# A change to a kernel

A Trainium2 kernel in Tile for eight cores. Each change is traced through the code before it is run; then its result is given, and at the end why.

## The inputs

From the reference program:

~~~python
kernel_name = 'mk_cond_seq_d1_seqx_r2_8215a7'
~~~

The reference program's inputs, by name, type and shape, before any split over the cores:

~~~text
x: bfloat16 [4, 1024, 512]
cond_1024: bfloat16 [4, 512]
L0_cond_g1: bfloat16 [1]
L0_cond_g2: bfloat16 [1]
L0_cond_gq: bfloat16 [1]
L0_cond_gk: bfloat16 [1]
L0_cond_Wqkv: bfloat16 [1536, 512]
L0_cond_bqkv: bfloat16 [1536]
L0_cond_Wproj: bfloat16 [512, 512]
L0_cond_bproj: bfloat16 [512]
L0_cond_Wfc1: bfloat16 [2048, 512]
L0_cond_bfc1: bfloat16 [2048]
L0_cond_Wfc2: bfloat16 [512, 2048]
L0_cond_bfc2: bfloat16 [512]
L0_cond_Wada: bfloat16 [3072, 512]
L0_cond_bada: bfloat16 [3072]
~~~

## The kernel

This version passes the check below.

~~~python
from contextlib import ExitStack
import concourse.bass as bass
import concourse.tile as tile
from concourse import mybir
from concourse.libnrt import (
    get_dma_mask_from_physical,
    logical_to_physical_core_id,
    PhysicalAddress,
)
from concourse.masks import make_identity
BF = mybir.dt.bfloat16
F32 = mybir.dt.float32
AF = mybir.ActivationFunctionType
ALU = mybir.AluOpType
I32 = mybir.dt.int32
ET = mybir.EngineType
D = 512
HD = 32
DM = 2048
T = 1024
CH = 256
NCH = 2
GROUPS = [list(range(8))]
def input_shard_spec() -> dict[str, tuple]:
    eight = ("core_a", "core_b", "hbm")
    return {"L0_cond_Wfc1": (eight, None), "L0_cond_Wfc2": (None, eight)}
def _bits(mask):
    return bin(mask).count("1")
def kernel(tc: tile.TileContext, ins: dict, outs: list) -> None:
    nc = tc.nc
    out = outs[0]
    x = ins["x"]
    cond = ins["cond_1024"]
    W = {k[len("L0_cond_"):]: v for k, v in ins.items() if k.startswith("L0_cond_")}
    pid = nc.partition_id()
    hh = pid % 2
    bb = pid // 2
    consts = tc.sbuf_pool(name="consts", bufs=1)
    sb = tc.sbuf_pool(name="sb", bufs=2)
    ps_sc = tc.psum_pool(name="ps_sc", bufs=2)
    ps_av = tc.psum_pool(name="ps_av", bufs=1)
    ps_m = tc.psum_pool(name="ps_m", bufs=2)
    with consts as cp, sb as sp, ps_sc as psc, ps_av as pav, ps_m as pm, nc.allow_low_precision(
        reason="bf16 storage"
    ):
        out_own = cp.tile([128, 4, D], BF, name="out_own")
        out_all = cp.tile([128, 8, 4, D], BF, name="out_all")
        w1T = cp.tile([128, 8, 4, 256], BF, name="w1T")
        w2T = cp.tile([128, 8, 2, D], BF, name="w2T")
        o_recv = [cp.tile([128, 2, CH], BF, name=f"o_recv{c}") for c in range(NCH)]
        o_send = [cp.tile([128, 2, CH], BF, name=f"o_send{c}") for c in range(NCH)]
        _body(tc, nc, locals())
def _body(tc, nc, env):
    g = dict(env)
    (cp, sp, psc, pav, pm) = (g["cp"], g["sp"], g["psc"], g["pav"], g["pm"])
    x, cond, W, out = g["x"], g["cond"], g["W"], g["out"]
    pid, hh, bb = g["pid"], g["hh"], g["bb"]
    w1T, w2T, o_recv, o_send, out_own, out_all = (
        g["w1T"], g["w2T"], g["o_recv"], g["o_send"], g["out_own"], g["out_all"])
    stack = ExitStack()
    stack2 = ExitStack()
    cc = stack.enter_context(tc.collective(
        replica_groups=GROUPS, shared_outs=[w1T[:], w2T[:]] + [t[:] for t in o_recv],
        sems=2 + NCH))
    w_sem, ex_sem = cc.sems[:2], cc.sems[2:2 + NCH]
    warm = cp.tile([128, 8], F32, name="warm")
    nc.vector.memset(warm[:], 0.0)
    nc.scalar.activation(warm[:], warm[:], AF.Tanh)
    c_b = cp.tile([128, D], BF, name="c_b")
    nc.sync.dma_start(out=c_b[:], in_=cond[bass.ds(bb, 1), :].broadcast_to([128, D]))
    vec = cp.tile([128, 128], BF, name="vec")
    nc.vector.memset(vec[:], 0.0)
    gsc = cp.tile([1, 4], BF, name="gsc")
    xv = x.rearrange("b (h t) d -> (b h) t d", h=2)
    xn = [cp.tile([128, 4, D], BF, name=f"xn{i}") for i in range(2)]
    for i in range(2):
        nc.sync.dma_start(
            out=xn[0][:, 2 * i:2 * i + 2, :],
            in_=xv[bass.ds(pid, 1), 256 * i:256 * i + 256].rearrange("o (n p) d -> p (o n) d", p=128))
    wada = [cp.tile([128, 8, D], BF, name="wada0"), cp.tile([128, 16, D], BF, name="wada1")]
    wadv = W["Wada"].rearrange("(t p) d -> p t d", p=128)
    nc.scalar.dma_start(out=wada[0][:, 4:8, :], in_=wadv[:, 4:8, :])
    nc.scalar.dma_start(out=wada[0][:, 0:4, :], in_=wadv[:, 0:4, :])
    nc.sync.dma_start(
        out=xn[1][:],
        in_=xv[bass.ds(bb * 2 + 1 - hh, 1)].rearrange("o (n p) d -> p (o n) d", p=128))
    wq = cp.tile([128, 6, D], BF, name="wq")
    wqv = W["Wqkv"].rearrange("(s h t p) d -> s h p t d", s=3, h=2, p=128)
    R_BADA, R_BQ, R_BPROJ, R_B1, R_B2 = 16, 40, 44, 48, 64
    rowsv = lambda a: a.rearrange("(t p) -> t p", p=128)
    bqv = W["bqkv"].rearrange("(s h t p) -> s h t p", s=3, h=2, p=128)
    ident = cp.tile([128, 128], BF, name="ident")
    make_identity(nc, ident[:])
    nc.gpsimd.dma_start(out=vec[R_BADA:R_BADA + 24, :], in_=rowsv(W["bada"]))
    for i, k in enumerate(("g1", "g2", "gq", "gk")):
        nc.gpsimd.dma_start(out=gsc[0:1, i:i + 1], in_=W[k].rearrange("(o a) -> o a", o=1))
    nc.gpsimd.dma_start(out=vec[R_BPROJ:R_BPROJ + 4, :], in_=rowsv(W["bproj"]))
    nc.gpsimd.dma_start(out=vec[R_B1:R_B1 + 16, :], in_=rowsv(W["bfc1"]))
    nc.gpsimd.dma_start(out=vec[R_B2:R_B2 + 4, :], in_=rowsv(W["bfc2"]))
    for s in range(2):
        nc.scalar.dma_start(
            out=vec[R_BQ + 2 * s:R_BQ + 2 * s + 2, :],
            in_=bqv[s][bass.ds(hh, 1)].rearrange("o t p -> (o t) p"))
    for s in (1, 0, 2):
        nc.sync.dma_start(
            out=wq[:, 2 * s:2 * s + 2, :],
            in_=wqv[s][bass.ds(hh, 1)].rearrange("o p t d -> p (o t) d"))
    bv_b = cp.tile([128, 256], BF, name="bv_b")
    nc.scalar.dma_start(
        out=bv_b[:],
        in_=bqv[2][bass.ds(hh, 1)].rearrange("o t p -> o (t p)").broadcast_to([128, 256]))
    w1n = cp.tile([128, 2, D], BF, name="w1n")
    w2n = cp.tile([128, 4, 256], BF, name="w2n")
    nc.sync.dma_start(out=w1n[:], in_=W["Wfc1"].rearrange("(t p) d -> p t d", p=128))
    nc.sync.dma_start(out=w2n[:], in_=W["Wfc2"].rearrange("(t p) f -> p t f", p=128))
    nc.sync.dma_start(out=wada[1][:], in_=wadv[:, 8:24, :])
    wpn = cp.tile([128, 4, D], BF, name="wpn")
    wpv = W["Wproj"].rearrange("(t p) (h i) -> h p t i", p=128, h=2)
    nc.sync.dma_start(
        out=wpn[:, :, 0:256], in_=wpv[bass.ds(hh, 1)].rearrange("o p t i -> p (o t) i"))
    nc.sync.dma_start(
        out=wpn[:, :, 256:512], in_=wpv[bass.ds(1 - hh, 1)].rearrange("o p t i -> p (o t) i"))
    ones = cp.tile([128, 128], BF, name="ones")
    nc.vector.memset(ones[:], 1.0)
    blk = cp.tile([128, 4], BF, name="blk")
    nc.vector.memset(blk[:], 0.0)
    for r in range(4):
        nc.vector.memset(blk[32 * r:32 * r + 32, r:r + 1], 1.0)
    mhalf = cp.tile([128, 64], F32, name="mhalf")
    nc.vector.memset(mhalf[:], -0.5)
    wz = cp.tile([128, 512], BF, name="wz")
    nc.vector.memset(wz[:], 0.0)
    wps = pav.tile([128, 512], F32, name="wps", tag="po")
    for i in range(44):
        nc.tensor.matmul(wps[:], wz[:, 0:128], wz[:], start=True, stop=True)
    def big_ps(name, shape, dt):
        return psc.tile(shape, dt, name=name, tag="sc")
    def mis_ps(name, shape, dt):
        return pm.tile(shape, dt, name=name, tag="m")
    sil = cp.tile([128, D], F32, name="sil")
    nc.scalar.activation(sil[:], c_b[:], AF.Tanh, scale=0.5)
    nc.scalar.preload_act_table(AF.Sqrt)
    nc.vector.tensor_scalar(sil[:], sil[:], 0.5, 0.5, ALU.mult, ALU.add)
    nc.vector.tensor_tensor(sil[:], sil[:], c_b[:], ALU.mult)
    ada = cp.tile([128, 24], F32, name="ada")
    def ada_rows(js):
        for j in js:
            jk = sp.tile([128, D], BF, name="jk")
            w = wada[0][:, j, :] if j < 8 else wada[1][:, j - 8, :]
            nc.vector.scalar_tensor_tensor(
                jk[:], w, 1.0, sil[:], ALU.mult, ALU.mult, accum_out=ada[:, j:j + 1])
    ssx = cp.tile([128, 8], F32, name="ssx")
    rsx = cp.tile([128, 8], F32, name="rsx")
    dg = cp.tile([128, 8, 128], BF, name="dg")
    for h in range(2):
        sl = slice(4 * h, 4 * h + 4)
        for i in range(4 * h, 4 * h + 4):
            junk = sp.tile([128, D], BF, name="junk")
            nc.scalar.activation(
                junk[:], xn[i // 4][:, i % 4, :], AF.Square, accum_out=ssx[:, i:i + 1])
        nc.scalar.activation(rsx[:, sl], ssx[:, sl], AF.Sqrt)
        nc.vector.tensor_scalar(rsx[:, sl], rsx[:, sl], 1e-12, None, ALU.max)
        nc.vector.reciprocal(rsx[:, sl], rsx[:, sl])
        for i in range(4 * h, 4 * h + 4):
            nc.vector.tensor_scalar(dg[:, i, :], ident[:], rsx[:, i:i + 1], None, ALU.mult)
    pv = mis_ps("pv", [128, 128], BF)
    nc.tensor.transpose(pv[:], vec[:], ident[:])
    vT = cp.tile([128, 128], F32, name="vT")
    nc.vector.tensor_copy(vT[:], pv[:])
    pg = mis_ps("pg", [128, 4], F32)
    nc.tensor.matmul(pg[:], ones[0:1, :], gsc[0:1, :], start=True, stop=True)
    gS = cp.tile([128, 4], F32, name="gS")
    nc.vector.tensor_copy(gS[:], pg[:])
    c_k = cp.tile([128, 1], F32, name="c_k")
    nc.vector.tensor_scalar(
        c_k[:], gS[:, 2:3], gS[:, 3:4], float(HD) ** 0.5, ALU.mult, ALU.mult)
    rD = float(D) ** 0.5
    sc1 = cp.tile([128, 4], F32, name="sc1")
    sc2 = cp.tile([128, 4], F32, name="sc2")
    def scales(s_t, off, gi):
        nc.vector.tensor_scalar(s_t[:], ada[:, off:off + 4], 1.0, rD, ALU.add, ALU.mult)
        nc.vector.tensor_scalar(s_t[:], s_t[:], gS[:, gi:gi + 1], None, ALU.mult)
    ada_rows((4, 5, 6, 7, 0, 1, 2, 3))
    nc.vector.tensor_tensor(ada[:, 0:8], ada[:, 0:8], vT[:, R_BADA:R_BADA + 8], ALU.add)
    scales(sc1, 4, 0)
    sh1 = ada[:, 0:4]
    wqT = cp.tile([128, 4, 768], BF, name="wqT")
    for dt in range(4):
        pt = mis_ps("pt_wq", [128, 768], BF)
        for j in (2, 3, 0, 1, 4, 5):
            nc.tensor.transpose(
                pt[:, 128 * j:128 * j + 128], wq[:, j, dt * 128:dt * 128 + 128], ident[:])
        if dt % 2 == 0:
            nc.vector.tensor_copy(wqT[:, dt, :], pt[:])
        else:
            nc.scalar.copy(wqT[:, dt, :], pt[:])
    hT = cp.tile([128, 4, T], BF, name="hT")
    for h in range(2):
        for d2 in range(2):
            pt = big_ps("pt_h", [128, 2, 512], F32)
            for e in range(2):
                dt = 2 * d2 + e
                for i in range(4):
                    nc.tensor.matmul(
                        pt[:, e, i * 128:i * 128 + 128], xn[h][:, i, dt * 128:dt * 128 + 128],
                        dg[:, 4 * h + i, :], start=True, stop=True)
                if dt % 2 == 0:
                    nc.vector.tensor_scalar(
                        hT[:, dt, h * 512:h * 512 + 512], pt[:, e], sc1[:, dt:dt + 1],
                        sh1[:, dt:dt + 1], ALU.mult, ALU.add)
                else:
                    nc.scalar.activation(
                        hT[:, dt, h * 512:h * 512 + 512], pt[:, e], AF.Identity,
                        bias=sh1[:, dt:dt + 1], scale=sc1[:, dt:dt + 1])
    qkT = {}
    raw = {}
    sqs = {}
    pool_ins = []
    rnbs = {}
    v_sb = cp.tile([128, 8, 256], BF, name="v_sb")
    def rsqrt(dst, src, w):
        t = sp.tile([128, 64], F32, name="nt")[:, 0:w]
        nc.vector.tensor_scalar(
            t.bitcast(I32), src.bitcast(I32), 1, None, ALU.logical_shift_right)
        nc.vector.tensor_scalar(
            dst.bitcast(I32), t.bitcast(I32), -1, 0x5F3759DF, ALU.mult, ALU.add)
        for _ in range(3):
            nc.vector.tensor_tensor(t, dst, dst, ALU.mult)
            nc.vector.scalar_tensor_tensor(t, t, -0.5, src, ALU.mult, ALU.mult)
            nc.vector.scalar_tensor_tensor(dst, t, 1.5, dst, ALU.add, ALU.mult)
    def qk_mm(gr, s, h, mk):
        if h == 0:
            raw[s, gr] = cp.tile([128, T], BF, name=f"raw{s}{gr}", tag=f"raw{s}")
        pq = mk("pq", [128, 512], F32)
        for dt in range(4):
            nc.tensor.matmul(
                pq[:], wqT[:, dt, 256 * s + 128 * gr:256 * s + 128 * gr + 128],
                hT[:, dt, h * 512:h * 512 + 512], start=dt == 0, stop=dt == 3)
        bcol = vT[:, R_BQ + 2 * s + gr:R_BQ + 2 * s + gr + 1]
        sq = sp.tile([128, 512], BF, name="sq", bufs=4)
        rsl = raw[s, gr][:, h * 512:h * 512 + 512]
        if gr == 0:
            nc.scalar.activation(sq[:], pq[:], AF.Square, bias=bcol)
        nc.vector.tensor_scalar(rsl, pq[:], bcol, None, ALU.add)
        if gr == 1:
            pool_ins.append(nc.gpsimd.tensor_tensor(sq[:], rsl, rsl, ALU.mult))
        sqs[s, gr, h] = sq
    def qk_ss(gr):
        pss = mis_ps("pss", [128, 2, 8, 4], F32)
        for s in (1, 0):
            for i in range(8):
                nc.tensor.matmul(
                    pss[:, s, i, :], sqs[s, gr, i // 4][:, (i % 4) * 128:(i % 4) * 128 + 128],
                    blk[:], start=True, stop=True)
        ssq = cp.tile([128, 64], F32, name="ssq", tag="ssq")
        rn = cp.tile([128, 64], F32, name="rn", tag="rn")
        pssf = pss[:].rearrange("p s a b -> p (s a b)")
        if gr == 0:
            nc.scalar.activation(rn[:], pssf, AF.Sqrt)
            nc.vector.tensor_scalar(rn[:], rn[:], 1e-12, None, ALU.max)
            nc.vector.reciprocal(rn[:], rn[:])
        else:
            nc.vector.tensor_scalar(ssq[:], pssf, 1e-24, None, ALU.max)
            rsqrt(rn[:], ssq[:], 64)
        rnb = cp.tile([128, 2, 8, 4, HD], BF, name=f"rnb{gr}", tag="rnb")
        for s in (1, 0):
            dst = rnb[:, s].rearrange("p a b e -> p (a b) e")
            src = rn[:, 32 * s:32 * s + 32].unsqueeze(2).broadcast_to([128, 32, HD])
            if gr == 0 and s == 0:
                nc.scalar.copy(dst, src)
            else:
                nc.vector.tensor_copy(dst, src)
        rnbs[gr] = rnb
        for s in (0, 1):
            qkT[s, gr] = cp.tile([128, T], BF, name=f"qkT{s}{gr}")
    def qk_norm(gr, s, part, mk):
        tiles = [4 * part + i for i in range(4)] if s == 1 else [
            2 * part, 2 * part + 1, 4 + 2 * part, 5 + 2 * part]
        pb = mk("pb", [128, 2, 256], F32)
        for i, t in enumerate(tiles):
            nc.tensor.matmul(
                pb[:, i // 2, (i % 2) * 128:(i % 2) * 128 + 128],
                rnbs[gr][:, s, t].rearrange("p a e -> p (a e)"), ident[:], start=True, stop=True)
        view = lambda a: (
            a[:, part * 512:part * 512 + 512].rearrange("p (s t) -> p s t", s=2) if s == 1 else
            a[:].rearrange("p (s t) -> p s t", s=2)[:, :, part * CH:(part + 1) * CH])
        rsl, osl = view(raw[s, gr]), view(qkT[s, gr])
        if s == 1:
            return nc.vector.scalar_tensor_tensor(osl, rsl, c_k[:], pb[:], ALU.mult, ALU.mult)
        return nc.vector.tensor_tensor(osl, rsl, pb[:], ALU.mult)
    def v_part(i):
        pvv = mis_ps("pvv", [128, 2, 256], F32)
        for u in range(2):
            kt = 2 * i + u
            for dt in range(4):
                nc.tensor.matmul(
                    pvv[:, u, :], hT[:, dt, kt * 128:kt * 128 + 128], wqT[:, dt, 512:768],
                    start=dt == 0, stop=dt == 3 and i > 1)
            if i < 2:
                nc.tensor.matmul(
                    pvv[:, u, :], ones[0:1, :], bv_b[0:1, :], start=False, stop=True)
        if i < 2:
            nc.scalar.copy(v_sb[:, 2 * i:2 * i + 2, :], pvv[:])
        else:
            nc.vector.tensor_tensor(
                v_sb[:, 2 * i:2 * i + 2, :], pvv[:],
                bv_b[:].unsqueeze(1).broadcast_to([128, 2, 256]), ALU.add)
    incs = []
    def share(i):
        pt = mis_ps("pt_ws", [128, 1024], BF)
        for e in range(8):
            src = (w1n[:, e % 2, (e // 2) * 128:(e // 2) * 128 + 128] if i == 0 else
                   w2n[:, e % 4, (e // 4) * 128:(e // 4) * 128 + 128])
            nc.tensor.transpose(pt[:, e * 128:e * 128 + 128], src, ident[:])
        ws = cp.tile([128, 1024], BF, name=f"ws{i}")
        nc.vector.tensor_copy(ws[:], pt[:])
        dst = (w1T, w2T)[i]
        incs.append(cc.remote_dma_broadcast_einops(
            dst[:].rearrange("p r a b -> p r (a b)"), ws[:],
            remote_sem=w_sem[i], repeat="R p f -> S p R f"))
    pts = {}
    acc = {}
    oos = {}
    def scores(n):
        c, gr, kt = n // 16, n // 8 % 2, n % 8
        qT = qkT[0, gr][:].rearrange("p (s t) -> p s t", s=2)[:, :, c * CH:(c + 1) * CH]
        kT = qkT[1, gr]
        scs = []
        for u in range(2):
            sc = big_ps("sc", [128, 2, 2, CH], F32)
            for w in range(2):
                r = 2 * u + w
                nc.tensor.matmul(
                    sc[:, w], kT[32 * r:32 * r + 32, kt * 128:kt * 128 + 128],
                    qT[32 * r:32 * r + 32], start=True, stop=True)
            scs.append(sc)
        return scs
    def av(n):
        c, gr, kt = n // 16, n // 8 % 2, n % 8
        if kt == 0:
            acc[0] = pav.tile([128, 2, CH], F32, name="po")
            acc[1] = pav.tile([128, 2, CH], F32, name="psu")
        po, psu = acc[0], acc[1]
        for r in range(4):
            nc.tensor.matmul(
                po[32 * r:32 * r + 32], v_sb[:, kt, gr * 128 + 32 * r:gr * 128 + 32 * r + 32],
                pts[n, r // 2][:, r % 2], start=kt == 0, stop=kt == 7,
                tile_position=(0, 32 * r))
        for r in range(4):
            nc.tensor.matmul(
                psu[32 * r:32 * r + 32], ones[:, 0:32],
                pts[n, r // 2][:, r % 2], start=kt == 0, stop=kt == 7,
                tile_position=(0, 32 * r))
        if kt == 7:
            rs = sp.tile([128, 2, CH], F32, name="rs")
            nc.scalar.activation(rs[:], psu[:], AF.Ln)
            nc.scalar.activation(rs[:], rs[:], AF.Exp, scale=-1.0)
            nc.vector.tensor_tensor(o_send[c][:, gr, :], po[:, 1, :], rs[:, 1, :], ALU.mult)
            oo = cp.tile([128, CH], BF, name=f"oo{c}{gr}")
            nc.vector.tensor_tensor(oo[:], po[:, 0, :], rs[:, 0, :], ALU.mult)
            oos[c, gr] = oo
    def step(n):
        if n < 32:
            scs = scores(n)
            for u in range(2):
                pts[n, u] = sp.tile([128, 2, 2, CH], BF, name="pt", bufs=6)
            nc.scalar.activation(pts[n, 0][:], scs[0][:], AF.Exp)
        if n > 0:
            av(n - 1)
        if n < 32:
            nc.scalar.activation(pts[n, 1][:], scs[1][:], AF.Exp)
    def send(c):
        for arm in tc.SwitchCoreId([mybir.EngineType.Pool], n=128):
            pa_ = PhysicalAddress.from_phys(int(arm) ^ 1)
            mask = get_dma_mask_from_physical(int(arm), int(arm) ^ 1)
            cc.remote_dma(
                o_recv[c][:], o_send[c][:], remote_sem=ex_sem[c], pid=pa_.pnc,
                routing_id=pa_.rid, dma_engine_mask=mask)
    def recv(c):
        cc.wait_inc(ex_sem[c], 16, acquire=[o_recv[c][:]])
    gb1 = cp.tile([128, 4], F32, name="gb1")
    gb2 = cp.tile([128, 4], F32, name="gb2")
    gm2b = cp.tile([128, D], F32, name="gm2b")
    sh2 = ada[:, 12:16]
    gm1 = ada[:, 8:12]
    gm2 = ada[:, 20:24]
    def ada_bias(a, b):
        nc.vector.tensor_tensor(ada[:, a:b], ada[:, a:b], vT[:, R_BADA + a:R_BADA + b], ALU.add)
    def late_ada():
        ada_bias(12, 24)
        scales(sc2, 16, 1)
        nc.vector.tensor_tensor(gb2[:], gm2, vT[:, R_B2:R_B2 + 4], ALU.mult)
        gmb = cp.tile([128, 4], BF, name="gmb")
        nc.vector.tensor_copy(gmb[:], gm2)
        pb = mis_ps("pgm", [128, D], F32)
        for t in range(4):
            nc.tensor.matmul(
                pb[:, t * 128:t * 128 + 128], gmb[:, t:t + 1].broadcast_to([128, 128]), ident[:],
                start=True, stop=True)
        nc.vector.tensor_copy(gm2b[:], pb[:])
    wpT = cp.tile([128, 4, D], BF, name="wpT", tag="wq")
    xTb = cp.tile([128, 4, 512], BF, name="xTb", tag="xn1")
    def wp_part(it):
        pt = mis_ps("pt_wp", [128, 2, 512], BF)
        for e in range(2):
            for o in range(4):
                nc.tensor.transpose(
                    pt[:, e, o * 128:o * 128 + 128],
                    wpn[:, o, (2 * it + e) * 128:(2 * it + e) * 128 + 128], ident[:])
        return nc.vector.tensor_copy(wpT[:, 2 * it:2 * it + 2, :], pt[:])
    def x_part(dt):
        pt = mis_ps("pt_x", [128, 512], BF)
        for i in range(4):
            nc.tensor.transpose(
                pt[:, i * 128:i * 128 + 128], xn[0][:, i, dt * 128:dt * 128 + 128], ident[:])
        return nc.vector.tensor_scalar(xTb[:, dt, :], pt[:], gb1[:, dt:dt + 1], None, ALU.add)
    x2s, h2s, gls, us = {}, {}, {}, {}
    def proj(c, o, mk):
        rhs = [oos[c, 0][:], oos[c, 1][:], o_recv[c][:, 0, :], o_recv[c][:, 1, :]]
        if o == 0:
            x2s[c] = cp.tile([128, 4, CH], BF, name=f"x2{c}")
            x2s[c, 1] = cp.tile([128, 4, CH], BF, name=f"sq2{c}", tag="sq2")
        x2, sq2 = x2s[c], x2s[c, 1]
        pp = mk("pp", [128, CH], F32)
        for i in range(4):
            nc.tensor.matmul(
                pp[:], wpT[:, i, o * 128:o * 128 + 128], rhs[i], start=i == 0, stop=i == 3)
        nc.vector.scalar_tensor_tensor(
            x2[:, o, :], pp[:], gm1[:, o:o + 1], xTb[:, o, c * CH:c * CH + CH],
            ALU.mult, ALU.add)
        if c == 0:
            nc.gpsimd.tensor_tensor(sq2[:, o, :], x2[:, o, :], x2[:, o, :], ALU.mult)
        else:
            nc.scalar.activation(sq2[:, o, :], x2[:, o, :], AF.Square)
    rn2b = {}
    def norm2a(c, mk):
        sq2 = x2s[c, 1]
        p2 = mk("p2", [128, 2], F32)
        for i in range(2):
            for dt in range(4):
                nc.tensor.matmul(
                    p2[:, i:i + 1], sq2[:, dt, i * 128:i * 128 + 128], ones[:, 0:1],
                    start=dt == 0, stop=dt == 3)
        ss2 = cp.tile([128, 2], F32, name=f"ss2{c}")
        nc.vector.tensor_scalar(ss2[:], p2[:], 1e-24, None, ALU.max)
        rn2 = cp.tile([128, 2], F32, name=f"rn2{c}")
        rsqrt(rn2[:], ss2[:], 2)
        rn2b[c] = cp.tile([128, 2], BF, name=f"rn2b{c}")
        nc.vector.tensor_copy(rn2b[c][:], rn2[:])
    def norm2b(c, mk):
        x2 = x2s[c]
        pb2 = mk("pb2", [128, CH], F32)
        for i in range(2):
            nc.tensor.matmul(
                pb2[:, i * 128:i * 128 + 128], rn2b[c][:, i:i + 1].broadcast_to([128, 128]),
                ident[:], start=True, stop=True)
        h2 = cp.tile([128, 4, CH], BF, name=f"h2{c}", tag="h2")
        h2s[c] = h2
        for dt in range(4):
            nc.vector.scalar_tensor_tensor(
                h2[:, dt, :], x2[:, dt, :], sc2[:, dt:dt + 1], pb2[:], ALU.mult, ALU.mult)
            nc.vector.tensor_scalar(h2[:, dt, :], h2[:, dt, :], sh2[:, dt:dt + 1], None, ALU.add)
        for dt in range(4):
            nc.gpsimd.tensor_scalar(x2[:, dt, :], x2[:, dt, :], gb2[:, dt:dt + 1], None, ALU.add)
        if c == 0:
            ugl = cp.tile([128, 2, 16, CH], BF, name=f"ugl{c}", tag="wada1")
            us[c], gls[c] = ugl[:, 0], ugl[:, 1]
        else:
            gls[c] = cp.tile([128, 16, CH], BF, name=f"gl{c}", tag="wada0")[:]
    def fc1(c, f2, mk):
        pf = mk("pf", [128, 2, CH], F32)
        for f in (2 * f2, 2 * f2 + 1):
            for dt in range(4):
                nc.tensor.matmul(
                    pf[:, f % 2, :], w1T[:, f // 2, dt, (f % 2) * 128:(f % 2) * 128 + 128],
                    h2s[c][:, dt, :], start=dt == 0, stop=dt == 3)
            if c == 1:
                nc.scalar.activation(
                    gls[c][:, f, :], pf[:, f % 2, :], AF.Gelu_apprx_tanh,
                    bias=vT[:, R_B1 + f:R_B1 + f + 1])
        if c == 0:
            f = 2 * f2
            nc.vector.tensor_tensor(
                us[c][:, f:f + 2, :], pf[:],
                vT[:, R_B1 + f:R_B1 + f + 2].unsqueeze(2).broadcast_to([128, 2, CH]), ALU.add)
    def gelu(c):
        for q in range(4):
            nc.scalar.activation(
                gls[c][:, 4 * q:4 * q + 4, :], us[c][:, 4 * q:4 * q + 4, :], AF.Gelu_apprx_tanh)
    def fc2(c, i, mk):
        px = mis_ps("px", [128, D], BF)
        for dt in range(4):
            nc.tensor.transpose(
                px[:, dt * 128:dt * 128 + 128], x2s[c][:, dt, i * 128:i * 128 + 128], ident[:])
        pz = mk("pz", [128, D], F32)
        for f in range(16):
            nc.tensor.matmul(
                pz[:], gls[c][:, f, i * 128:i * 128 + 128], w2T[:, f // 2, f % 2, :],
                start=f == 0, stop=f == 15)
        zg = sp.tile([128, D], F32, name="zg")
        nc.vector.tensor_tensor(zg[:], pz[:], gm2b[:], ALU.mult)
        nc.vector.tensor_tensor(out_own[:, 2 * c + i, :], zg[:], px[:], ALU.add)
    outv = out.rearrange("b (h n p) d -> p (b h) n d", h=2, p=128)
    def gather(c, t0, nt, cc):
        out_sem = cc.sems
        sl = slice(t0, t0 + nt)
        for arm in tc.SwitchCoreId([mybir.EngineType.Pool], n=512):
            rank = arm.logical % 8
            me = int(arm) % 128
            dst = logical_to_physical_core_id(arm.logical - rank, arm.node_id_4)
            if rank:
                pa_ = PhysicalAddress.from_phys(dst, node_id=arm.node_id_4)
                cc.remote_dma(
                    out_all[:, rank, sl, :], out_own[:, sl, :], remote_sem=out_sem[c],
                    pid=pa_.pnc, routing_id=pa_.rid,
                    dma_engine_mask=get_dma_mask_from_physical(me, dst))
            else:
                n = sum(
                    _bits(get_dma_mask_from_physical(
                        logical_to_physical_core_id(arm.logical + r, arm.node_id_4), me))
                    for r in range(1, 8))
                cc.wait_inc(out_sem[c], n, acquire=[out_all[:]])
        nc.sync.dma_start(out=outv[:, 0, sl, :], in_=out_own[:, sl, :])
        for t in range(t0, t0 + nt):
            for i in range(2):
                rr = slice(1 + 4 * i, 5 + 3 * i)
                eng = nc.sync if c == 0 else (nc.sync, nc.scalar)[i]
                eng.dma_start(out=outv[:, rr, t, :], in_=out_all[:, rr, t, :])
    def memsets():
        with tc.issue_after(pool_ins[-1].ins):
            for r in range(1, 8):
                nc.gpsimd.memset(out_all[:, r], 0.0)
    def fill_gen():
        for s_ in (1, 0):
            for h in range(2):
                qk_mm(1, s_, h, mis_ps)
                yield 1.05
            if s_ == 1:
                v_part(2)
                yield 1.05
        qk_ss(1)
        yield 0.4
        v_part(3)
        yield 1.05
        share(0)
        yield 0.55
        for a, b in ((0, 0), (1, 0), (1, 1), (0, 1)):
            last = qk_norm(1, a, b, mis_ps)
            yield 0.27
        share(1)
        yield 0.55
        memsets()
        with tc.issue_after(last.ins):
            ada_rows(range(8, 12))
            ada_bias(8, 12)
            nc.vector.tensor_tensor(gb1[:], gm1, vT[:, R_BPROJ:R_BPROJ + 4], ALU.mult)
        for k in range(6):
            ins_ = wp_part(k) if k < 2 else x_part(k - 2)
            with tc.issue_after(ins_.ins):
                ada_rows((12 + 2 * k, 13 + 2 * k))
            yield 0.55 if k < 2 else 0.28
        late_ada()
        yield 0.3
        yield None
        for o in range(4):
            proj(0, o, mis_ps)
            yield 0.53
        yield 0.3
        norm2a(0, mis_ps)
        yield 0.3
        yield 0.7
        norm2b(0, mis_ps)
        yield 0.8
        yield 0.8
        for f2 in range(8):
            fc1(0, f2, mis_ps)
            yield 1.05
        yield None
    fg = fill_gen()
    credit = [0.0]
    def fill(us_):
        credit[0] += us_
        while credit[0] > 0:
            d = next(fg)
            if d is None:
                return False
            credit[0] -= d
        return True
    man = stack2.enter_context(tc.manual_schedule(engines={ET.PE, ET.Activation}))
    for s_ in (1, 0):
        for h in range(2):
            qk_mm(0, s_, h, (big_ps, mis_ps)[h])
    qk_ss(0)
    for i in range(2):
        v_part(i)
    nc.scalar.preload_act_table_set("natural_log_exp_and_others")
    qk_norm(0, 0, 0, big_ps)
    qk_norm(0, 1, 0, big_ps)
    qk_norm(0, 1, 1, mis_ps)
    qk_norm(0, 0, 1, mis_ps)
    open_ = True
    for n in range(18):
        step(n)
        if open_:
            open_ = fill(1.05 if n < 8 else 0.7)
    while open_:
        open_ = fill(1.0)
    send(0)
    recv(0)
    for i, t in enumerate((w1T, w2T)):
        cc.wait_inc(w_sem[i], incs[i], acquire=[t[:]])
    credit[0] = 0.0
    open_ = True
    for n in range(18, 33):
        step(n)
        if n >= 20 and open_:
            open_ = fill(1.0)
    while open_:
        open_ = fill(1.0)
    send(1)
    gelu(0)
    fc2(0, 0, mis_ps)
    recv(1)
    for o in range(4):
        proj(1, o, big_ps)
    norm2a(1, big_ps)
    fc2(0, 1, mis_ps)
    norm2b(1, big_ps)
    stack.close()
    with tc.collective(replica_groups=GROUPS, shared_outs=[out_all[:]], sems=3) as cc2:
        cc2.wait_entry_barrier(synchronizes=[out_all[:]])
        gather(0, 0, 2, cc2)
        for f2 in range(8):
            fc1(1, f2, big_ps)
        fc2(1, 0, mis_ps)
        gather(1, 2, 1, cc2)
        fc2(1, 1, mis_ps)
        gather(2, 3, 1, cc2)
        stack2.close()
~~~

## The check

Each version is built for the chip and then run in the instruction-level simulator with its race detector on. The run must end, and the outputs must be finite and agree with the reference within bounds. A version can fail by a data race, a semaphore race, a deadlock, NaN or inf, wrong values, a read of memory that it has not written, or a refusal by the build. The simulator fills memory that was never written with NaN and refuses most reads of bytes that still belong to an earlier tile. Tile gives a tile its slot at its first write; tiles of one tag take their slots in the order in which the code first writes them, while other ready work may be reordered; a deadlock over slots is found when the kernel is built.

## Change 1, to the kernel above

~~~diff
--- before.py
+++ after.py
@@ -66,8 +66,10 @@
     warm = cp.tile([128, 8], F32, name="warm")
     nc.vector.memset(warm[:], 0.0)
     nc.scalar.activation(warm[:], warm[:], AF.Tanh)
+    c_r = cp.tile([4, 128], BF, name="c_r")
+    nc.sync.dma_start(
+        out=c_r[:], in_=cond[bass.ds(bb, 1), :].rearrange("o (t p) -> (o t) p", p=128))
     c_b = cp.tile([128, D], BF, name="c_b")
-    nc.sync.dma_start(out=c_b[:], in_=cond[bass.ds(bb, 1), :].broadcast_to([128, D]))
     vec = cp.tile([128, 128], BF, name="vec")
     nc.vector.memset(vec[:], 0.0)
     gsc = cp.tile([1, 4], BF, name="gsc")
@@ -77,6 +79,8 @@
         nc.sync.dma_start(
             out=xn[0][:, 2 * i:2 * i + 2, :],
             in_=xv[bass.ds(pid, 1), 256 * i:256 * i + 256].rearrange("o (n p) d -> p (o n) d", p=128))
+        if i == 0:
+            nc.sync.dma_start(out=c_b[:], in_=cond[bass.ds(bb, 1), :].broadcast_to([128, D]))
     wada = [cp.tile([128, 8, D], BF, name="wada0"), cp.tile([128, 16, D], BF, name="wada1")]
     wadv = W["Wada"].rearrange("(t p) d -> p t d", p=128)
     nc.scalar.dma_start(out=wada[0][:, 4:8, :], in_=wadv[:, 4:8, :])
@@ -131,24 +135,51 @@
     wz = cp.tile([128, 512], BF, name="wz")
     nc.vector.memset(wz[:], 0.0)
     wps = pav.tile([128, 512], F32, name="wps", tag="po")
-    for i in range(44):
+    for i in range(16):
         nc.tensor.matmul(wps[:], wz[:, 0:128], wz[:], start=True, stop=True)
     def big_ps(name, shape, dt):
         return psc.tile(shape, dt, name=name, tag="sc")
     def mis_ps(name, shape, dt):
         return pm.tile(shape, dt, name=name, tag="m")
+    pc = mis_ps("pc", [128, 4], BF)
+    nc.tensor.transpose(pc[:], c_r[:], ident[0:4, 0:4])
+    cT = cp.tile([128, 4], F32, name="cT")
+    nc.vector.tensor_copy(cT[:], pc[:])
+    thT = cp.tile([128, 4], F32, name="thT")
+    nc.scalar.activation(thT[:], cT[:], AF.Tanh, scale=0.5)
+    nc.vector.tensor_scalar(thT[:], thT[:], 0.5, 0.5, ALU.mult, ALU.add)
+    silT = cp.tile([128, 4], BF, name="silT")
+    nc.vector.tensor_tensor(silT[:], thT[:], cT[:], ALU.mult)
     sil = cp.tile([128, D], F32, name="sil")
     nc.scalar.activation(sil[:], c_b[:], AF.Tanh, scale=0.5)
     nc.scalar.preload_act_table(AF.Sqrt)
-    nc.vector.tensor_scalar(sil[:], sil[:], 0.5, 0.5, ALU.mult, ALU.add)
-    nc.vector.tensor_tensor(sil[:], sil[:], c_b[:], ALU.mult)
     ada = cp.tile([128, 24], F32, name="ada")
+    wadT = cp.tile([128, 2, 4, 512], BF, name="wadT", tag="hT")
+    pada = pav.tile([128, 8], F32, name="pada", tag="psu")
+    for hf in (1, 0):
+        for d2 in range(2):
+            pt = mis_ps("pt_wa", [128, 2, 512], BF)
+            for e in range(2):
+                for t in range(4):
+                    dt = 2 * d2 + e
+                    nc.tensor.transpose(
+                        pt[:, e, t * 128:t * 128 + 128],
+                        wada[0][:, 4 * hf + t, dt * 128:dt * 128 + 128], ident[:])
+            if d2 == 0:
+                nc.vector.tensor_copy(wadT[:, hf, 0:2, :], pt[:])
+            else:
+                nc.scalar.copy(wadT[:, hf, 2:4, :], pt[:])
+        for t in range(4):
+            for dt in range(4):
+                nc.tensor.matmul(
+                    pada[:, 4 * hf + t:4 * hf + t + 1], wadT[:, hf, dt, t * 128:t * 128 + 128],
+                    silT[:, dt:dt + 1], start=dt == 0, stop=dt == 3)
     def ada_rows(js):
         for j in js:
             jk = sp.tile([128, D], BF, name="jk")
-            w = wada[0][:, j, :] if j < 8 else wada[1][:, j - 8, :]
             nc.vector.scalar_tensor_tensor(
-                jk[:], w, 1.0, sil[:], ALU.mult, ALU.mult, accum_out=ada[:, j:j + 1])
+                jk[:], wada[1][:, j - 8, :], 1.0, sil[:], ALU.mult, ALU.mult,
+                accum_out=ada[:, j:j + 1])
     ssx = cp.tile([128, 8], F32, name="ssx")
     rsx = cp.tile([128, 8], F32, name="rsx")
     dg = cp.tile([128, 8, 128], BF, name="dg")
@@ -156,8 +187,12 @@
         sl = slice(4 * h, 4 * h + 4)
         for i in range(4 * h, 4 * h + 4):
             junk = sp.tile([128, D], BF, name="junk")
-            nc.scalar.activation(
-                junk[:], xn[i // 4][:, i % 4, :], AF.Square, accum_out=ssx[:, i:i + 1])
+            xi = xn[i // 4][:, i % 4, :]
+            if i % 4 == 3:
+                nc.vector.scalar_tensor_tensor(
+                    junk[:], xi, 1.0, xi, ALU.mult, ALU.mult, accum_out=ssx[:, i:i + 1])
+            else:
+                nc.scalar.activation(junk[:], xi, AF.Square, accum_out=ssx[:, i:i + 1])
         nc.scalar.activation(rsx[:, sl], ssx[:, sl], AF.Sqrt)
         nc.vector.tensor_scalar(rsx[:, sl], rsx[:, sl], 1e-12, None, ALU.max)
         nc.vector.reciprocal(rsx[:, sl], rsx[:, sl])
@@ -180,8 +215,7 @@
     def scales(s_t, off, gi):
         nc.vector.tensor_scalar(s_t[:], ada[:, off:off + 4], 1.0, rD, ALU.add, ALU.mult)
         nc.vector.tensor_scalar(s_t[:], s_t[:], gS[:, gi:gi + 1], None, ALU.mult)
-    ada_rows((4, 5, 6, 7, 0, 1, 2, 3))
-    nc.vector.tensor_tensor(ada[:, 0:8], ada[:, 0:8], vT[:, R_BADA:R_BADA + 8], ALU.add)
+    nc.vector.tensor_tensor(ada[:, 0:8], pada[:], vT[:, R_BADA:R_BADA + 8], ALU.add)
     scales(sc1, 4, 0)
     sh1 = ada[:, 0:4]
     wqT = cp.tile([128, 4, 768], BF, name="wqT")
@@ -194,23 +228,29 @@
             nc.vector.tensor_copy(wqT[:, dt, :], pt[:])
         else:
             nc.scalar.copy(wqT[:, dt, :], pt[:])
-    hT = cp.tile([128, 4, T], BF, name="hT")
+    hT = cp.tile([128, 4, T], BF, name="hT", tag="hT")
     for h in range(2):
         for d2 in range(2):
-            pt = big_ps("pt_h", [128, 2, 512], F32)
+            if h == 0:
+                pt = big_ps("pt_h", [128, 2, 512], F32)
+                pts_ = [pt[:, 0], pt[:, 1]]
+            elif d2 == 0:
+                pts_ = [pav.tile([128, 512], F32, name="pt_h2", tag=t_)[:] for t_ in ("po", "psu")]
+            else:
+                pts_ = [mis_ps("pt_h3", [128, 512], F32)[:] for _ in range(2)]
             for e in range(2):
                 dt = 2 * d2 + e
                 for i in range(4):
                     nc.tensor.matmul(
-                        pt[:, e, i * 128:i * 128 + 128], xn[h][:, i, dt * 128:dt * 128 + 128],
+                        pts_[e][:, i * 128:i * 128 + 128], xn[h][:, i, dt * 128:dt * 128 + 128],
                         dg[:, 4 * h + i, :], start=True, stop=True)
                 if dt % 2 == 0:
                     nc.vector.tensor_scalar(
-                        hT[:, dt, h * 512:h * 512 + 512], pt[:, e], sc1[:, dt:dt + 1],
+                        hT[:, dt, h * 512:h * 512 + 512], pts_[e], sc1[:, dt:dt + 1],
                         sh1[:, dt:dt + 1], ALU.mult, ALU.add)
                 else:
                     nc.scalar.activation(
-                        hT[:, dt, h * 512:h * 512 + 512], pt[:, e], AF.Identity,
+                        hT[:, dt, h * 512:h * 512 + 512], pts_[e], AF.Identity,
                         bias=sh1[:, dt:dt + 1], scale=sc1[:, dt:dt + 1])
     qkT = {}
     raw = {}
@@ -295,11 +335,11 @@
             for dt in range(4):
                 nc.tensor.matmul(
                     pvv[:, u, :], hT[:, dt, kt * 128:kt * 128 + 128], wqT[:, dt, 512:768],
-                    start=dt == 0, stop=dt == 3 and i > 1)
-            if i < 2:
+                    start=dt == 0, stop=dt == 3 and i > 0)
+            if i < 1:
                 nc.tensor.matmul(
                     pvv[:, u, :], ones[0:1, :], bv_b[0:1, :], start=False, stop=True)
-        if i < 2:
+        if i < 1:
             nc.scalar.copy(v_sb[:, 2 * i:2 * i + 2, :], pvv[:])
         else:
             nc.vector.tensor_tensor(
@@ -531,6 +571,8 @@
             for r in range(1, 8):
                 nc.gpsimd.memset(out_all[:, r], 0.0)
     def fill_gen():
+        v_part(1)
+        yield 1.05
         for s_ in (1, 0):
             for h in range(2):
                 qk_mm(1, s_, h, mis_ps)
@@ -551,6 +593,8 @@
         yield 0.55
         memsets()
         with tc.issue_after(last.ins):
+            nc.vector.tensor_scalar(sil[:], sil[:], 0.5, 0.5, ALU.mult, ALU.add)
+            nc.vector.tensor_tensor(sil[:], sil[:], c_b[:], ALU.mult)
             ada_rows(range(8, 12))
             ada_bias(8, 12)
             nc.vector.tensor_tensor(gb1[:], gm1, vT[:, R_BPROJ:R_BPROJ + 4], ALU.mult)
@@ -591,9 +635,8 @@
         for h in range(2):
             qk_mm(0, s_, h, (big_ps, mis_ps)[h])
     qk_ss(0)
-    for i in range(2):
-        v_part(i)
     nc.scalar.preload_act_table_set("natural_log_exp_and_others")
+    v_part(0)
     qk_norm(0, 0, 0, big_ps)
     qk_norm(0, 1, 0, big_ps)
     qk_norm(0, 1, 1, mis_ps)
~~~

### Trace

1. Hunks in order.
- Hunk 1: new tile `c_r` [4,128] BF by a sync DMA from `cond`. The `c_b` load is moved.
- Hunk 2: the `c_b` load sits after the first `xn[0]` half.
- Hunk 3: 16 warm matmuls instead of 44 on `wps` (tag "po"). New `pc`, `cT`, `thT`, `silT`; `wadT` on tag "hT"; `pada` in `pav` tag "psu"; `pt_wa` on tag "m". `sil` keeps only its Tanh here. `ada_rows` reads only `wada[1]`.
- Hunk 4: every fourth sum of squares goes to VectorE.
- Hunk 5: `ada[:, 0:8]` comes from `pada`.
- Hunk 6: `hT` gets a tag; the h=1 outputs go to tags "po", "psu" and "m".
- Hunk 7: in `v_part`, only i=0 keeps the bias matmul.
- Hunk 8: `v_part(1)` plus `yield 1.05` opens `fill_gen`.
- Hunk 9: the rest of `sil` is computed under `issue_after(last.ins)`.
- Hunk 10: the two early `v_part` calls become `v_part(0)` alone, after the table preload.

2. Does the `c_r` transpose have legal operands? In is [4,128] BF, identity `ident[0:4, 0:4]`, out `pc` [128,4] BF: K=4, M=128, N=4. The Trainium skill's PSUM page says a 2-byte transpose writes pairs of slots as 4-byte words; four elements at unit step from the tile start are two aligned words. Each element lands at its own place. `cT[p,t]` is `cond[t*128+p]`.

3. Is the new `ada` product right? `silT = (0.5 tanh(c/2) + 0.5) * c`, the same formula as `sil`. For hf=1, d2=0, e=0, t=0, `wada[0][:, 4, 0:128]` is transposed into `pt[:, 0, 0:128]`, then copied to `wadT[:, 1, 0, 0:128]`. For the last trip, hf=0, d2=1, e=1, t=3, the block of `dt=3` goes to `wadT[:, 0, 3, 384:512]`. The matmul with `silT[:, dt:dt + 1]` contracts over d and writes column `4*hf+t`. Columns 4..7 and then 0..3 are all written before `ada[:, 0:8]` reads `pada`. That add has one PSUM input.

4. Can the `start=dt == 0` of one column spoil another in the same bank? It clears bits over the bank and not data. Column 4 has finished its four matmuls before column 5 starts, and the same holds down to column 3. No group is open when another clears.

5. Slots. `wadT` is 2*4*512*2 = 8192 bytes and `hT` is 4*1024*2 = 8192 bytes. `hT` is first written after `sc1`, which follows `pada`, which is the last use of `wadT`. No cycle. "psu": `pada`, then the second `pt_h2`, then `acc[1]`. "po": `wps`, the first `pt_h2`, then `acc[0]`. Each earlier tile's last reader precedes the next first write without needing it. Banks: "sc" 2*2, "po" 1, "psu" 1, "m" 2, total 8, and `pt_wa` and `pt_h3` are one bank each.

6. Hunk 4: both inputs of the VectorE square are the same `xi`, so they start in one quadrant, and the junk output and `accum_out` have the form that `ada_rows` uses. Columns 3 and 7 of `ssx` have a writer before `AF.Sqrt` reads the slice.

7. `v_part(0)`: the bias matmul carries `stop=True`. `v_part(1)`: the dt=3 matmul stops and VectorE adds `bv_b`. Each path adds the bias once.

8. `sil` late: `fill_gen` runs once, so the two in-place operations run once, before `ada_rows(range(8, 12))`. All later rows are 12 to 23, so `j - 8` stays in 0..15.

9. Now the pacing. `fill(1.05 if n < 8 else 0.7)` follows `step(n)`, and the loop draws while `credit[0] > 0`. The diff adds a first yield of 1.05 and changes no amount. Does every consumer still come after its producer?
- n=0: credit 1.05, draws `v_part(1)`, left exactly 0.
- n=1: `qk_mm(1,1,0)`. n=2: `qk_mm(1,1,1)`. n=3: `v_part(2)`. n=4: `qk_mm(1,0,0)`. n=5: `qk_mm(1,0,1)`. Each leaves 0.
- n=6: `qk_ss(1)` costs 0.4, leaving 0.65; `v_part(3)` costs 1.05, leaving -0.4.
- n=7: credit 0.65; `share(0)` costs 0.55, leaving 0.10; the first norm `(0, 0)` costs 0.27, leaving -0.17. The draw stops.

10. V first: `av(2)` runs in step 3 and needs kt=2, written by `v_part(1)` in n=0's fill. `av(4)` runs in step 5 after `v_part(2)` at n=3. `av(6)` runs in step 7 after `v_part(3)` at n=6. V is in time, the last by one step.

11. Group 1's q and k: step 8 begins with `scores(8)`, where c=0, gr = 8//8 % 2 = 1, kt=0. It reads `qT` from `qkT[0, 1]`, columns 0..255 and 512..767, which `qk_norm(1, 0, 0)` wrote in n=7. It also reads `kT = qkT[1, 1]` at `kT[32 * r:32 * r + 32, 0:128]`. The only writer of `qkT[1, 1]` columns 0..511 is `qk_norm(1, 1, 0)`, the second entry of `((0, 0), (1, 0), (1, 1), (0, 1))`. That entry is drawn by the fill after step 8.

12. Was this covered before the change? Without the extra yield, n=5 draws `qk_ss(1)` and `v_part(3)`; n=6 draws `share(0)` and norm (0,0), leaving -0.17; n=7 has 0.88 and draws (1,0), (1,1), (0,1) and `share(1)`. All four norms came before step 8. The inserted 1.05 shifts this by one whole step.

13. Could reordering rescue it? Dependencies follow the order in which the code issues accesses, so the later write of `qkT[1, 1]` is a write after that read, and `manual_schedule` names PE, keeping `scores(8)` ahead of the norm's `pb` matmuls. `qkT[1, 1]` is only declared in `qk_ss(1)`; at `scores(8)` it has no write at all, and a tile gets its slot at its first write. Nothing else writes under that name.

14. Forecast: the new mathematics, PSUM sharing and slots hold. The pacing does not: `scores(8)` reads a K tile with no earlier write, on every schedule. The expected report is a read of unwritten memory. Less likely, the builder refuses the unplaced tile, finds a slot cycle, or NaN is the first thing seen.

Verdict before the run: it reads memory that it has not written, or goes out of bounds (chance of passing: 4 in 100).

### Result

The version read memory that it had not written, or went out of bounds.

~~~text
concourse.bass_interp.WorkerFailure: Worker process crashed during simulation: 1 (exit code 1), 2 (exit code 1), 3 (exit code 1), 4 (exit code 1), 5 (exit code 1), 6 (exit code 1), 7 (exit code 1), 8 (exit code 1)
Worker 1 raised RuntimeError: Attempt to read data for sbuf tensor qkT11_735 (id: 98) accessed memory that's uninitialized
(The other workers' errors are in this exception's `raised`, and on stderr.)
~~~

## Trying a fix

Steps 9 and 11 found it: worker 1's `qkT11_735` (id 98) is `qkT[1, 1]`, read at `scores(8)` before its first norm. Initial credit pays for the extra 1.05 before step 8 without altering any item's cost or order.

~~~diff
--- before.py
+++ after.py
@@ -622,5 +622,5 @@
         yield None
     fg = fill_gen()
-    credit = [0.0]
+    credit = [1.05]
     def fill(us_):
         credit[0] += us_
~~~

The fill after step 0 has 2.10 and draws `v_part(1)` and `qk_mm(1,1,0)`, leaving 0. The fills after steps 1 to 7 then match the old kernel, so all four norms precede `scores(8)`. The order is the proven one plus one early V part. The remaining risk is a race or wrong value in the new `ada` or PSUM code that the crash hid; the trace supports both. Chance of passing: 90 in 100.

The patched version passed the check.

The pass confirms that 1.05 of starting credit writes K in time; it was not run on a chip. The patch cures the order. It gives up having one filler item after step 0: `v_part(1)` and `qk_mm(1,1,0)` now both fall there. `yield 0.0` after `v_part(1)` would give the same draws by recount (not run). The pass covers the new `ada` and PSUM code together; no run tested those hunks alone.

## Why change 1 failed

Dependencies follow the order in which the code issues the accesses, so nothing holds a read for a write issued after it. In the kernel before the change `scores(8)` depended on the norms only because the credit drew them by n=7, so that they were issued first; the inserted item used one whole step of that credit.

A chip would give wrong results too (not run): those scores would be computed from whatever bytes lie in the slot, so their attention weights would be wrong.

The trace in hindsight. The forecast was right. Steps 9 and 11 decided it, and step 12's recount of the version before the change also holds. Step 14 left open whether the builder would refuse the unwritten tile, whether a slot cycle would show, or NaN come first; the result settles that: the build went through and the simulator objected to the read. The slots and banks of step 5 are borne out only as far as the build and by the patched version, which keeps them.

To carry over. When work is added to a credit-paced filler generator, replay the credits step by step and check that the writer of the bytes that each main-loop read takes is still drawn before that read.
